# A change to a kernel

A Trainium2 kernel in raw Bass. Each change is traced through the code before it is run; then its result is given, and at the end why.

## The inputs

From the reference program:

~~~python
kernel_name = 'mk_audio_tower_d2_tok_audfeat768_r4_478e80'
~~~

The reference program's inputs, by name, type and shape:

~~~text
x: float32 [32, 125, 192]
L0_attn_W_qkv: float32 [192, 576]
L0_attn_W_proj: float32 [192, 192]
L0_attn_b_proj: float32 [192]
L0_attn_proj_mat: float32 [44, 16]
L0_ffn_Wqk: float32 [192, 384]
L0_ffn_bqk: float32 [384]
L0_ffn_Wv: float32 [3, 192, 64]
L0_ffn_bv: float32 [3, 64]
L0_ffn_conv_w: float32 [64, 1, 3]
L0_ffn_conv_b: float32 [64]
L0_ffn_glob: float32 [4, 64]
L0_ffn_pos_bias: float32 [64, 64]
L0_ffn_Wg1: float32 [192, 32]
L0_ffn_bg1: float32 [32]
L0_ffn_Wg2: float32 [32, 3]
L0_ffn_bg2: float32 [3]
L0_ffn_Wp: float32 [192, 192]
L0_ffn_bp: float32 [192]
L1_attn_w_qkv: float32 [576, 192]
L1_attn_b_qkv: float32 [576]
L1_attn_w_proj: float32 [192, 192]
L1_attn_b_proj: float32 [192]
L1_ffn_Wg: float32 [192, 8]
L1_ffn_W1: float32 [8, 192, 768]
L1_ffn_b1: float32 [8, 768]
L1_ffn_W2: float32 [8, 768, 192]
L1_ffn_b2: float32 [8, 192]
~~~

## The kernel

This version passes the check below. Parts that the changes do not touch are left out, as marked.

~~~python
from contextlib import ExitStack
import numpy as np
import concourse.bass as bass
from concourse import mybir
F32 = mybir.dt.float32
BF16 = mybir.dt.bfloat16
I32 = mybir.dt.int32
U32 = mybir.dt.uint32
ALU = mybir.AluOpType
ACT = mybir.ActivationFunctionType
AX = mybir.AxisListType.X
SEQS, SEQ_IN, D = 32, 125, 192
T = 64
P = 128
TOKENS = SEQS * T
TILES = TOKENS // P
NU = 4
TURNS = TILES // NU
C = D // 2
H, HD = 12, 16
HC = H // 2
M = 44
FEPS = 1e-4
LNEPS = 1e-5
E3, HD3 = 3, 64
EX, FF = 8, 768
FT = FF // P
# ... lines 28 to 32 left out
for _name, _cols in (("a_qkv", 2 * 3 * D), ("feat", HC * M), ("a_out", 2 * D), ("f_qk", 2 * 2 * D), ("f_v", 2 * D),
                     ("f_g1", 2 * 32), ("f_g2", E3), ("f_out", 2 * D), ("conv", 4), ("l_qkv", 2 * 3 * D),
                     ("l_out", 2 * D), ("m_g", 2 * EX)):
    _W[_name] = (_n, _n + _cols)
    _n += _cols
NW = _n
# ... lines 39 to 45 stand in the diff
    _n += _cols
NK = _n
def shape_constants():
    k = np.zeros((P, NK), np.float32)
    def put(name, rows, value):
        a, b = _K[name]
# ... lines 52 to 57 stand in the diff
    for h in range(HC):
        blk[16 * h:16 * h + 16, h] = HD ** -0.25
    put("block", C, blk.reshape(C, -1))
# ... lines 61 to 72 left out
    cos, sin = np.cos(fr.astype(np.float64)), np.sin(fr.astype(np.float64))
    cos, sin = np.tile(cos, (2, 1)), np.tile(sin, (2, 1))
    cos = np.concatenate([cos, cos], -1)
# ... lines 76 to 86 left out
def audio_tower(nc, x, weights, consts, pos_bias, w1, w2, b2, out):
    ctx = ExitStack()
    with ctx:
        def sb(name, shape, dt=F32):
            return ctx.enter_context(nc.sbuf_tensor(name, shape, dt))
        def each(name, shape, dt=F32):
            return [sb(f"{name}{u}", shape, dt) for u in range(NU)]
        def sem(name):
            return ctx.enter_context(nc.semaphore(name))
# ... lines 96 to 101 left out
        W = sb("weights_sb", [C + 1, NW])
        K = sb("consts_sb", [P, NK])
        def wv(name, c=None, rows=C):
            a, b = _W[name]
            if c is not None:
                n = (b - a) // 2
                a, b = a + c * n, a + c * n + n
            return W[0:rows, a:b]
        def kc(name, rows=P):
            return K[0:rows, _K[name][0]:_K[name][1]]
        ident = kc("ident")
        feat = wv("feat")
        bf_ident = sb("bf_ident", [P, P], BF16)
        bf_causal = sb("bf_causal", [P, P], BF16)
# ... lines 116 to 129 stand in the diff
        actT = each("actT", [C + 1, 2 * P])
        xnT = each("xnT", [C + 1, 2 * P])
        rows = each("rows", [P, 3 * D])
        hs = [r[:, 0:D] for r in rows]
        xn = [r[:, D:2 * D] for r in rows]
# ... lines 135 to 141 stand in the diff
        def cut(start, n):
            return [shared[:, NU * start + u * n:NU * start + (u + 1) * n] for u in range(NU)]
        big_a = cut(0, FF)
        k1 = cut(FF, H * M)
        pad = cut(FF + H * M, 6 * P)
# ... lines 147 to 155 left out
        g1T = each("g1T", [33, P])
        rsm = sb("router_small", [P, 192])
        gate = sb("gate", [P, TILES])
        slots = sb("slots", [P, TILES], U32)
# ... lines 160 to 166 stand in the diff
            xT_ps xT_sb sc_ps nmx p_sb pT_ps pT_sb px_ps hstore xstore kT_ps v_ps k_sb vbd dash_ps kd
# ... lines 168 to 174 stand in the diff
        r_diff, r_exp, r_onehot, r_count, r_slots = (sem(n) for n in ("r_diff", "r_exp", "r_onehot", "r_count", "r_slots"))
        scattered, gathered, out_row, out_done = sem("scattered"), [sem(f"gathered{j}") for j in range(4)], sem("out_row"), sem("out_done")
        Z = {n: ev("m_" + n) for n in "xT_ps xT_sb h_ps h_sb hT_ps hT_sb y_ps y_sb".split()}
        Z.update({n: ev_dma("m_" + n) for n in ("x_in", "y_out")})
        block = ctx.enter_context(nc.Block())
        def bank(u, b):
            return ps[:, 2 * u + b, :]
        def banks(u, a, b):
            return ps[:, 2 * u + a:2 * u + b, :]
# ... lines 184 to 189 left out
        def stage_counts(eng, i):
            return [[[eng.snap(i * (3 * NU) + (before + NU * r + u + 1)) for u in range(NU)] for r in range(3)] for before in (0, TILES)]
        def v_rows(u, b, par):
            return bank(u, 1)[T * b:T * b + T, 0:D].rearrange("p (c r d) -> p c r d", c=HC, r=2)[:, :, par, :]
        def v_place(u, b, par):
            return vl[u][T * par:T * par + T, :].rearrange("p (b c r d) -> p b c r d", b=2, c=HC, r=2)[:, b, :, par, 0:HD]
        def features(pe, u):
            for half in range(2):
                pe.matmul(bank(u, half)[:, 0:HC * M], qkT[u][:, half * P:half * P + P], feat[:, :], start=True, stop=True)
            for half in range(2):
                last = pe.matmul(bank(u, 1)[:, 264 + HC * half:264 + HC * half + HC], qksq[u][:, half * P:half * P + P], kc("diag", C),
                                 start=True, stop=True)
# ... lines 202 to 207 left out
        def _(sp):
            sp.dma_start(K[:, :], consts).then_inc(consts_in, 16)
            sp.dma_start(W[:, 0:NW_A], weights[:, 0:NW_A]).then_inc(wa_in, 16)
            xt = x.rearrange("(t p) d -> t p d", p=P)
            with sp.Fori(0, TURNS) as i:
                n1 = turn(sp, i)
                for u in range(NU):
                    sp.wait_ge(S["px_ps"][u], n1[u])
# ... lines 216 to 224 stand in the diff
                sp.dma_start(xn[u][:, :], xst[u]).then_inc(Z["x_in"][u], 16)
            with sp.Fori(0, SLOT_TILES // NU - 1) as i:
                n1 = turn(sp, i)
                for u in range(NU):
                    sp.wait_ge(Z["xT_ps"][u], n1[u])
                    sp.dma_start(xn[u][:, :], xst[bass.ds(NU * i + u + NU, 1)].rearrange("o p d -> (o p) d")).then_inc(Z["x_in"][u], 16)
                for u in range(NU):
                    sp.wait_ge(Z["y_sb"][u], n1[u] + CREDIT)
                    sp.dma_start(yst[bass.ds(NU * i + u, 1)].rearrange("o p d -> (o p) d"), att[u][:, :]).then_inc(Z["y_out"][u], 16)
            for u in range(NU):
                sp.wait_ge(Z["y_sb"][u], CREDIT + SLOT_TILES - NU + u + 1)
                sp.dma_start(yst[SLOT_TILES - NU + u], att[u][:, :]).then_inc(Z["y_out"][u], 16)
# ... lines 237 to 242 left out
        def _(act):
# ... lines 244 to 249 left out
            with act.Fori(0, TURNS) as i:
# ... lines 251 to 254 left out
                for u in range(NU):
                    act.wait_ge(S["nmx"][u], n1[u])
                    act.activation(att[u][:, 0:P], bank(u, 1)[:, 0:P], ACT.Exp, scale=D ** -0.5, bias=small[u][:, 1:2],
                                   accum_out=small[u][:, 2:3]).then_inc(S["p_sb"][u], 1)
# ... lines 259 to 268 left out
            with act.Fori(0, TURNS) as i:
# ... lines 270 to 282 left out
                for u in range(NU):
                    act.wait_ge(S["q1T_ps"][u], n1[u])
                    act.activation(big_a[u][0:2 * M, :].rearrange("p (b n) -> p b n", b=2), banks(u, 0, 2)[0:2 * M, :, 0:3 * P],
                                   ACT.Copy, bias=FEPS).then_inc(S["q1T_sb"][u], 1)
                def output_stage(r):
                    for u in range(NU):
                        act.wait_ge(S["attT_ps"][u], m[r][u])
                        act.activation(actT[u][0:C, :], bank(u, 1)[0:C, 0:2 * P], ACT.Copy).then_inc(S["attT_sb"][u], 1)
                    for u in range(NU):
                        act.wait_ge(S["xnT_ps"][u], l[r][u])
                        act.activation(xnT[u][0:C, :], bank(u, 0)[0:C, 0:2 * P], ACT.Copy).then_inc(S["xnT_sb"][u], 1)
                output_stage(0)
                for u in range(NU):
                    act.wait_ge(S["fqk_ps"][u], n1[u])
                    act.activation(g1T[u][0:32, :], bank(u, 0)[0:32, 3 * P:4 * P], ACT.Relu).then_inc(S["g1_sb"][u], 1)
                    act.activation(big_a[u][0:HD3, 0:3 * P], bank(u, 0)[0:HD3, 0:3 * P], ACT.Copy).then_inc(S["qf_sb"][u], 1)
# ... lines 299 to 316 stand in the diff
                    act.activation(big_a[u][:, 0:2 * D], bank(u, 0)[:, 0:2 * D], ACT.Copy).then_inc(S["lqk_sb"][u], 1)
                    act.wait_ge(S["lv_ps"][u], n1[u])
                    for par in range(2):
                        last = act.activation(v_place(u, 0, par), v_rows(u, 0, par), ACT.Copy)
# ... lines 321 to 328 stand in the diff
                for u in range(NU):
                    act.wait_ge(S["lpT_ps"][u], n1[u])
                    act.activation(big_a[u][:, :].rearrange("p (b n) -> p b n", b=2), banks(u, 0, 2)[:, :, 0:3 * P],
                                   ACT.Copy).then_inc(S["lpT_sb"][u], 1)
                output_stage(2)
            act.wait_ge(r_diff, 1)
            act.activation(big_b[2][:, P:2 * P], big_b[2][:, 0:P], ACT.Exp).then_inc(r_exp, 1)
            with act.Fori(0, SLOT_TILES // NU) as i:
                n1 = turn(act, i)
                for u in range(NU):
                    act.wait_ge(Z["h_ps"][u], n1[u])
                    act.activation(big_b[u][:, :].rearrange("p (b n) -> p b n", b=2), banks(u, 0, 2)[:, :, 0:FF // 2],
                                   ACT.Silu).then_inc(Z["h_sb"][u], 1)
        @block.tensor
        def _(pe):
# ... lines 344 to 347 left out
            def transposes(dst_bank, rows, src, cols, n, at=0, stride=P):
                for c in range(n):
                    last = pe.transpose(dst_bank[0:cols, at + stride * c:at + stride * c + rows], src[:, c * cols:(c + 1) * cols], ident)
                return last
# ... lines 352 to 395 left out
            with pe.Fori(0, TURNS) as i:
# ... lines 397 to 428 left out
                def output_stage(r, w):
# ... lines 430 to 435 left out
                    for u in range(NU):
                        pe.wait_ge(S["xnr"][u], l[r][u])
                        transposes(bank(u, 0), P, xn[u], C, 2).then_inc(S["xnT_ps"][u], 1)
# ... lines 439 to 448 left out
                                             xnT[u][0:k, c * P:c * P + P], start=c == 0, stop=c == 1)
                    last.then_inc(S["fqk_ps"][u], 1)
                    project(bank(u, 1)[:, 0:D], xnT[u], "f_v", True).then_inc(S["fv_ps"][u], 1)
                for u in range(NU):
                    pe.wait_ge(S["g1_sb"][u], n1[u])
                    pe.wait_ge(S["vf_sb"][u], n1[u])
                    pe.matmul(bank(u, 1)[:, D:D + E3], g1T[u][:, :], wv("f_g2", rows=33), start=True, stop=True).then_inc(S["gl_ps"][u], 1)
                for u in range(NU):
                    pe.wait_ge(S["qf_sb"][u], n1[u])
                    pe.wait_ge(S["kf_sb"][u], n1[u])
                    for e in (1, 2, 0):
                        if e == 0:
                            pe.wait_ge(S["conv"][u], n1[u])
                        q = qc[u][:, :] if e == 0 else big_a[u][0:HD3, e * P:e * P + P]
                        dst = bank(u, 0)[:, e * P:e * P + P]
# ... lines 464 to 468 left out
                    last.then_inc(S["fs_ps"][u], 1)
                for u in range(NU):
                    pe.wait_ge(S["fp_sb"][u], n1[u])
                    transposes(bank(u, 1), P, big_b[u], P, 3).then_inc(S["fpT_ps"][u], 1)
# ... lines 473 to 479 left out
                for u in range(NU):
# ... lines 481 to 484 left out
                    last.then_inc(S["lqk_ps"][u], 1)
                    for c in range(2):
                        k = C + c
                        last = pe.matmul(bank(u, 1)[:, 0:D], xnT[u][0:k, c * P:c * P + P], wv("l_qkv", c, k)[:, 2 * D:3 * D], start=c == 0, stop=c == 1)
                    last.then_inc(S["lv_ps"][u], 1)
                for u in range(NU):
# ... lines 491 to 512 stand in the diff
                    for b in range(2):
                        last = transposes(bank(u, b), P, big_c[u][:, b * 3 * P:(b + 1) * 3 * P], P, 3)
                    last.then_inc(S["lpT_ps"][u], 1)
                for u in range(NU):
                    pe.wait_ge(S["lpT_sb"][u], n1[u])
# ... lines 518 to 521 left out
                    last.then_inc(S["lo_ps"][u], 1)
                output_stage(2, "l_out")
                for u in range(NU):
                    pe.wait_ge(S["xnT_sb"][u], l[2][u])
                    project(bank(u, 1)[:, 0:EX], xnT[u], "m_g", False).then_inc(S["lg_ps"][u], 1)
            pe.wait_ge(r_onehot, 1)
            pe.matmul(bank(0, 0)[:, 0:P], kc("triu"), big_b[2][:, 4 * P:5 * P], start=True, stop=True)
# ... lines 529 to 535 stand in the diff
                expert = [pe.value_load(tile_ex[0:1, bass.ds(NU * i + u, 1)], min_val=0, max_val=EX - 1) for u in range(NU)]
                for u in range(NU):
                    pe.wait_ge(Z["x_in"][u], x_n)
                    transposes(bank(u, 0), P, xn[u], C, 2).then_inc(Z["xT_ps"][u], 1)
                for u in range(NU):
                    pe.wait_ge(Z["xT_sb"][u], n1[u])
                    pe.wait_ge(Z["y_sb"][u], n1[u])
# ... lines 543 to 547 left out
                    last.then_inc(Z["h_ps"][u], 1)
                for u in range(NU):
                    pe.wait_ge(Z["h_sb"][u], n1[u])
                    for b in range(2):
                        last = transposes(bank(u, b), P, big_b[u][:, b * 3 * P:(b + 1) * 3 * P], P, 3)
# ... lines 553 to 562 stand in the diff
            count = [0]
            base = [0]
            def mark(ins):
                count[0] += 1
                ins.then_inc(vstep, 1)
                return count[0]
            def after(step):
                dve.wait_ge(vstep, base[0] + step)
            def loop_base(eng_i, before, per_turn):
                base[0] = dve.snap(eng_i * per_turn + before)
# ... lines 573 to 579 stand in the diff
                dve.memset(g1T[u][32:33, :], 1.0)
                dve.memset(vf[u][:, :], 1.0)
            dve.wait_ge(consts_in, 16)
            dve.tensor_copy(bf_ident[:, :], ident)
            dve.tensor_copy(bf_causal[:, :], kc("causal"))
            dve.tensor_copy(bf_half[:, :], kc("half", 2))
            dve.tensor_copy(bf_split[:, :], kc("split", 2))
# ... lines 587 to 610 stand in the diff
            def dash(u):
                return banks(u, 0, 2)[:, :, 0:HC * M].rearrange("p b (h n) -> p b h n", h=HC)
            STEPS_A = 6 * NU
            with dve.Fori(0, TURNS) as i:
                n1 = turn(dve, i)
                loop_base(i, 0, STEPS_A)
                for u in range(NU):
# ... lines 618 to 620 left out
                    dve.tensor_scalar(small[u][:, 1:2], small[u][:, 0:1], -D ** -0.5, None, ALU.mult).then_inc(S["nmx"][u], 1)
                for u in range(NU):
                    dve.wait_ge(S["pT_ps"][u], n1[u])
                    dve.tensor_copy(big_b[u][:, 0:P], bank(u, 0)[:, 2 * P:3 * P]).then_inc(S["pT_sb"][u], 1)
# ... lines 625 to 632 left out
                    dve.tensor_scalar(hs[u][:, :], bank(u, 1)[:, P:P + D], small[u][:, 3:4], None, ALU.mult).then_inc(S["hrow"][u], 1)
                layernorm(n1, token_row)
                for u in range(NU):
                    dve.wait_ge(S["v_ps"][u], n1[u])
                    for b in range(2):
                        dst = vbd_all[T * b:T * b + T, bass.ds(NU * i + u, 1), :].rearrange("p o (c b r d) -> p (o c) b r d", c=HC, b=2, r=2)
                        last = dve.tensor_copy(dst[:, :, b, :, 0:HD], bank(u, 1)[T * b:T * b + T, 320:512].rearrange("p (c r d) -> p c r d", c=HC, r=2))
                    last.then_inc(S["vbd"][u], 1)
                for u in range(NU):
# ... lines 642 to 645 left out
                    minus_norms(u, kd_all[:, bass.ds(NU * i + u, 1), :].rearrange("p o n -> p (o n)"), small[u][:, 20:32]).then_inc(S["kd"][u], 1)
                assert count[0] == STEPS_A, count
            before = TURNS * STEPS_A
            base[0] = 0
            dve.wait_ge(vstep, before)
            dve.reduce_max(kmax[:, 0:1], kmx_all[:, :], AX).then_inc(k_max, 1)
            dve.wait_ge(k_maxall, 1)
            dve.tensor_scalar(kmax[:, 2:3], kmax[:, 1:2], -1.0, None, ALU.mult).then_inc(k_negmax, 1)
            dve.wait_ge(wb_in, 32)
# ... lines 655 to 661 stand in the diff
                loop_base(i, before, STEPS_B)
                for u in range(NU):
                    dve.wait_ge(S["kv_ps"][u], n1[u] + CREDIT)
                    dve.wait_ge(S["store"][u], n1[u])
                    dve.tensor_tensor(kvs[u][:, :].rearrange("p (c n) -> p c n", c=HC), bank(u, 1)[0:2 * M, 0:408].rearrange("p (c n) -> p c n", c=HC),
                                      kc("kvmask", 2 * M).unsqueeze(1).broadcast_to([2 * M, HC, 68]), ALU.mult).then_inc(S["kv_sb"][u], 1)
                for u in range(NU):
# ... lines 669 to 673 left out
                    minus_norms(u, qe[u][:, :], small[u][:, 32:44]).then_inc(S["qe"][u], 1)
                for u in range(NU):
# ... lines 676 to 680 left out
                    for b in range(2):
                        rows = slice(T * b, T * b + T)
# ... lines 683 to 685 left out
                def output_stage(r):
                    def row(u):
# ... lines 688 to 692 left out
                        dve.tensor_tensor(hs[u][:, :], bank(u, 1)[:, 2 * P:2 * P + D], old, ALU.add).then_inc(S["hrow"][u], 1)
                    layernorm(l[r], row)
                output_stage(0)
# ... lines 696 to 703 stand in the diff
                    after(mark(dve.tensor_scalar(qc[u][:, :], q, conv_w(1), conv_w(3), ALU.mult, ALU.add)))
                    after(mark(dve.scalar_tensor_tensor(out=y2[:, :, 1:T], in0=q2[:, :, 0:T - 1], scalar=conv_w(0), in1=y2[:, :, 1:T],
# ... lines 706 to 762 stand in the diff
                                      small[u][:, 57:60].unsqueeze(2).broadcast_to([P, E3, HD3]), ALU.mult).then_inc(S["attr"][u], 1)
                output_stage(1)
                for u in range(NU):
                    dve.wait_ge(S["lv_ps"][u], n1[u])
# ... lines 767 to 772 stand in the diff
                    mx = small[u][:, 20:32].rearrange("p (b h) -> p b h", b=2)
                    a = mark(dve.tensor_reduce(mx, sc, AX, ALU.max))
                    after(a)
                    dve.tensor_tensor(big_c[u][:, :].rearrange("p (b h n) -> p b h n", b=2, h=HC), sc,
                                      mx.unsqueeze(3).broadcast_to([P, 2, HC, T]), ALU.subtract).then_inc(S["pl"][u], 1)
                for u in range(NU):
                    dve.wait_ge(S["lo_ps"][u], n1[u])
# ... lines 780 to 782 left out
                    dve.tensor_tensor(att[u][:, :].rearrange("p (h d) -> p h d", h=H), lo[:, :, 0:HD],
                                      small[u][:, 20:32].unsqueeze(2).broadcast_to([P, H, HD]), ALU.mult).then_inc(S["attr"][u], 1)
# ... lines 785 to 787 left out
                    dve.tensor_copy(lg_all[:, bass.ds(NU * i + u, 1), :].rearrange("p o n -> p (o n)"), bank(u, 1)[:, 0:EX]).then_inc(S["lg"][u], 1)
# ... lines 789 to 791 left out
            def step(ins):
# ... lines 793 to 815 left out
            for sh in (1, 2, 4, 8):
                dst = te(big_b[0], k + 1)
# ... lines 818 to 837 left out
            dve.tensor_copy(slots[:, :], s16[0]).then_inc(r_slots, 1)
            past = big_b[1][:, 0:SLOT_TILES * EX].rearrange("p (s e) -> p s e", e=EX)
            step(dve.tensor_tensor(past, src.unsqueeze(1).broadcast_to([P, SLOT_TILES, EX]),
                                   kc("slot").unsqueeze(2).broadcast_to([P, SLOT_TILES, EX]), ALU.is_le))
# ... lines 842 to 849 stand in the diff
                for u in range(NU):
                    dve.wait_ge(Z["hT_ps"][u], n1[u])
                    dve.tensor_copy(big_c[u][:, :].rearrange("p (b n) -> p b n", b=2), banks(u, 0, 2)[:, :, 0:3 * P]).then_inc(Z["hT_sb"][u], 1)
# ... lines 853 to 859 stand in the diff
                                         op0=ALU.mult, op1=ALU.add).then_inc(out_row, 1)
        @block.gpsimd
        def _(pool):
            pool.wait_ge(consts_in, 16)
            pool.memset(vbd_all, 0.0).then_inc(pstep, 1)
            for u in range(NU):
                pool.memset(pad[u][:, :], 0.0).then_inc(pstep, 1)
                pool.memset(vl[u][:, :], 0.0).then_inc(pstep, 1)
            pool.wait_ge(pstep, 1 + 2 * NU)
# ... lines 869 to 877 left out
            def rstd(u, value):
                pool.wait_ge(S["mv"][u], value[u])
                pool.tensor_tensor(stats[u][:, 11:12], stats[u][:, 9:10], kc("eps")[:, 0:1], ALU.add).then_inc(S["var_eps"][u], 1)
                pool.wait_ge(S["var_eps"][u], value[u])
                pool.tensor_tensor(stats[u][:, 10:11], stats[u][:, 11:12], kc("eps")[:, 1:2], ALU.pow).then_inc(S["rstd"][u], 1)
            with pool.Fori(0, TURNS) as i:
# ... lines 884 to 886 left out
                for u in range(NU):
                    pool.wait_ge(S["hrow"][u], n1[u])
                    pool.tensor_copy(h_all[:, bass.ds(NU * i + u, 1), :].rearrange("p o d -> p (o d)"), hs[u][:, :]).then_inc(S["hstore"][u], 1)
                for u in range(NU):
                    pool.wait_ge(S["xnT_sb"][u], n1[u])
                    pool.tensor_copy(x_all[0:C, bass.ds(NU * i + u, 1), :].rearrange("p o d -> p (o d)"), xnT[u][0:C, :]).then_inc(S["xstore"][u], 1)
            pool.wait_ge(k_max, 1)
            pool.partition_all_reduce(kmax[:, 1:2], kmax[:, 0:1], P, bass.bass_isa.ReduceOp.max).then_inc(k_maxall, 1)
            pool.wait_ge(zero_out, 16)
            before = 1 + 2 * NU
            ROPE_STEPS = NU
            with pool.Fori(0, TURNS) as i:
                n1 = turn(pool, i)
                m, l = stage_counts(pool, i)
                rbase = pool.snap(i * ROPE_STEPS + before)
                for u in range(NU):
                    pool.wait_ge(S["k1e"][u], n1[u])
                    pool.tensor_tensor(k1[u][:, :], k1[u][:, :], kc("eps")[:, 2:3].broadcast_to([P, H * M]), ALU.add).then_inc(S["k1"][u], 1)
                for u in range(NU):
                    rstd(u, l[0])
                for u in range(NU):
                    rstd(u, l[1])
                for u in range(NU):
                    pool.wait_ge(S["lqk_sb"][u], n1[u])
                    src = big_a[u][:, 0:2 * D].rearrange("p (h r d) -> p h r d", r=2, d=8)
                    sin = kc("sin").rearrange("p (h r d) -> p h r d", r=2, d=8)
                    sw = big_b[u][:, 0:2 * D].rearrange("p (h r d) -> p h r d", r=2, d=8)
                    for r in range(2):
# ... lines 915 to 924 stand in the diff
                for u in range(NU):
                    pool.wait_ge(S["xnr"][u], l[2][u])
                    pool.tensor_copy(h_all[:, bass.ds(NU * i + u, 1), :].rearrange("p o d -> p (o d)"), hs[u][:, :])
                    pool.tensor_copy(x_all[:, bass.ds(NU * i + u, 1), 0:D].rearrange("p o d -> p (o d)"), xn[u][:, :]).then_inc(S["store"][u], 1)
            pool.wait_ge(zero_out, 16)
            pool.wait_ge(r_slots, 1)
            pool.wait_ge(S["store"][1], CREDIT + TILES)
# ... lines 932 to 934 left out
            for u in range(NU):
                pool.wait_ge(Z["y_out"][u], CREDIT + 16 * (SLOT_TILES // NU))
# ... lines 937 to 941 left out
def chunks(w, bias=None):
    n = w.shape[1]
    o = np.zeros((C + 1, 2, n), np.float32)
    o[:C, 0], o[:C, 1] = w[:C], w[C:]
    if bias is not None:
        o[C, 1] = bias
    return o.reshape(C + 1, 2 * n)
def kernel(**inputs):
# ... lines 950 to 955 left out
    def put(name, value):
        lo, hi = _W[name]
# ... lines 958 to 963 stand in the diff
    put("f_qk", chunks(by_expert(a["L0_ffn_Wqk"]), by_expert(a["L0_ffn_bqk"])))
    put("f_v", chunks(a["L0_ffn_Wv"].transpose(1, 0, 2).reshape(D, D), a["L0_ffn_bv"].reshape(-1)))
    put("f_g1", chunks(a["L0_ffn_Wg1"], a["L0_ffn_bg1"]))
# ... lines 967 to 973 stand in the diff
    pos[:T, :T] = pos[T:, T:] = a["L0_ffn_pos_bias"]
    w1 = np.concatenate([chunks(a["L1_ffn_W1"][e], a["L1_ffn_b1"][e]) for e in range(EX)], 1)
# ... lines 976 to 985 left out
~~~

## The check

Each version is built for the chip and then run in the instruction-level simulator with its race detector on. The run must end, and the outputs must be finite and agree with the reference within bounds. A version can fail by a data race, a semaphore race, a deadlock, NaN or inf, wrong values, a read of memory that it has not written, or a refusal by the build. The simulator fills memory that was never written with NaN and refuses most reads of bytes that still belong to an earlier tile. The race detector takes semaphore waits and drains, with what follows from them, as order. Queue order serves between TensorE's matmuls and transposes, except in the row-tile case below; on another engine it does not order a compute instruction's write after an earlier compute instruction's read, whatever the distance. It also counts as data races, when nothing orders them, two engines on one PSUM bank and 32-partition quadrant, reads included; two matmuls from different row tiles of one tiling mode into one bank and quadrant; and two Pool instructions in which different Q7 cores both read or both write the same 16 partitions, the cores being counted from each operand's start partition. A wait on an engine's compute instruction covers its earlier compute instructions. Most reads of SBUF or PSUM bytes last written under another tensor's name are refused, padding included.

## Change 1, to the kernel above

~~~diff
--- before.py
+++ after.py
@@ -39,7 +39,7 @@
 NW_A = _W["feat"][1]
 _K = {}
 _n = 0
-for _name, _cols in (("ident", P), ("half", P), ("split", P), ("block", HC * M), ("diag", HC), ("causal", P),
+for _name, _cols in (("ident", P), ("fold", T), ("half", P), ("split", P), ("block", HC * M), ("diag", HC), ("causal", P),
                      ("kvmask", 68), ("cos", 2 * D), ("sin", 2 * D), ("triu", P), ("eidx", E3), ("eord", EX),
                      ("thr", TILES), ("slot", SLOT_TILES), ("eps", 3)):
     _K[_name] = (_n, _n + _cols)
@@ -52,6 +52,7 @@
         k[:rows, a:b] = value
     put("ident", P, np.eye(P))
     seq = np.arange(P) // T
+    put("fold", P, np.tile(np.eye(T), (2, 1)))
     put("half", 2, np.stack([seq == 0, seq == 1]))
     put("split", 2, BIG * np.stack([seq == 1, seq == 0]))
     blk = np.zeros((C, HC, M))
@@ -116,14 +117,13 @@
         bf_half = sb("bf_half", [2, P], BF16)
         bf_split = sb("bf_split", [2, P], BF16)
         bias_mask = sb("bias_mask", [P, P])
-        ones_row = sb("ones_row", [1, P])
         h_all = sb("h_all", [P, TILES, D])
         x_all = sb("x_all", [P, TILES, 2 * P])
         stash = sb("stash", [P, TILES * (H * M + HC * 68)])
         kd_all = stash[:, 0:TILES * H * M].rearrange("p (t n) -> p t n", t=TILES)
         vbd_all = stash[:, TILES * H * M:].rearrange("p (t n) -> p t n", t=TILES)
         w1_sb = stash[:, 0:EX * 2 * FF]
-        b2_sb = W[0:1, 0:EX * D]
+        b2_sb = stash[:, EX * 2 * FF:EX * (2 * FF + D)]
         kmx_all = sb("kmx_all", [P, TILES])
         kmax = sb("kmax", [P, 4])
         lg_all = sb("lg_all", [P, TILES, EX])
@@ -135,7 +135,8 @@
         att = [r[:, 2 * D:3 * D] for r in rows]
         kvs = [r[0:2 * M, 0:HC * 68] for r in rows]
         stats = each("stats", [P, 16])
-        small = each("small", [P, 64])
+        small_all = sb("small", [P, NU, 64])
+        small = [small_all[:, u, :] for u in range(NU)]
         big_b = each("big_b", [P, FF])
         big_c = each("big_c", [P, FF])
         shared = sb("shared", [P, NU * (FF + H * M + 6 * P + 2 * HC * 34)])
@@ -160,7 +161,7 @@
         tile_ex = sb("tile_ex", [P, SLOT_TILES], I32)
         ps = ctx.enter_context(nc.psum_tensor("ps", [P, 8, 512], F32))
         consts_in, wa_in, wb_in, moe_in = sem("consts_in"), sem("wa_in"), sem("wb_in"), sem("moe_in")
-        w1_in, zero_out = sem("w1_in"), sem("zero_out")
+        w1_in, b2_in, zero_out = sem("w1_in"), sem("b2_in"), sem("zero_out")
         setup_v, setup_pe, ready, ready_p = sem("setup_v"), sem("setup_pe"), sem("ready"), sem("ready_p")
         x_in = ev_dma("x_in")
         S = {n: ev(n) for n in """
@@ -168,7 +169,7 @@
             hrow mv var_eps rstd xnr xnT_ps xnT_sb attr attT_ps attT_sb pr_ps
             k1e k1 qT_ps q_sb kv_ps qd_ps kv_sb qe qx q1T_ps q1T_sb num_ps
             fqk_ps fv_ps g1_sb qf_sb vf_sb kf_sb conv gl_ps gs ge gp gep fs_ps nf fp_sb fpT_ps fpT_sb fo_ps
-            lqk_ps lv_ps lqk_sb lv_a lv_d rope lT_ps lT_sb ls_half ls_ps pl px lpT_ps lpT_sb lo_ps store lg_ps lg
+            lqk_ps lv_ps lqk_sb lv_a lv_d rope lT_ps lk_ps lT_sb lk_sb ls_half ls_ps pl px lpT_ps lpT_sb lo_ps store lg_ps lg
             """.split()}
         k_max, k_maxall, k_negmax = sem("k_max"), sem("k_maxall"), sem("k_negmax")
         vstep, pstep = sem("vstep"), sem("pstep")
@@ -216,9 +217,9 @@
                     sp.dma_start(xin[u][:, :], xt[bass.ds(NU * i + u, 1)].rearrange("o p d -> (o p) d")).then_inc(x_in[u], 16)
             sp.wait_ge(S["kv_ps"][0], CREDIT + TILES)
             sp.dma_start(w1_sb[0:C + 1, :], w1).then_inc(w1_in, 16)
+            sp.dma_start(b2_sb, b2.broadcast_to([P, EX * D])).then_inc(b2_in, 16)
             sp.wait_ge(S["lg"][0], CREDIT + TILES)
             sp.dma_start(w2_sb, w2).then_inc(moe_in, 16)
-            sp.dma_start(b2_sb, b2).then_inc(moe_in, 16)
             sp.wait_ge(scattered, 16 * TILES)
             xst, yst = (a.rearrange("(t p) d -> t p d", p=P) for a in (xs_dram, ys_dram))
             for u in range(NU):
@@ -299,18 +300,16 @@
                     act.wait_ge(S["fv_ps"][u], n1[u])
                     act.activation(vf[u][:, :].rearrange("p (e n) -> p e n", e=E3)[:, :, 0:HD3],
                                    bank(u, 1)[:, 0:D].rearrange("p (e n) -> p e n", e=E3), ACT.Copy).then_inc(S["vf_sb"][u], 1)
-                for u in range(NU):
-                    act.wait_ge(S["gs"][u], n1[u])
-                    act.activation(small[u][:, 8:11], small[u][:, 4:7], ACT.Exp, accum_out=small[u][:, 11:12]).then_inc(S["ge"][u], 1)
-                for u in range(NU):
-                    act.wait_ge(S["gp"][u], n1[u])
-                    act.activation(small[u][:, 16:19], small[u][:, 12:15], ACT.Exp).then_inc(S["gep"][u], 1)
+                act.wait_ge(S["gs"][0], n1[NU - 1])
+                act.activation(small_all[:, :, 8:11], small_all[:, :, 4:7], ACT.Exp).then_inc(S["ge"][0], NU)
                 for u in range(NU):
                     act.wait_ge(S["nf"][u], n1[u])
                     for e in range(E3):
                         last = act.activation(big_b[u][:, e * P:e * P + P], bank(u, 0)[:, e * P:e * P + P], ACT.Exp,
                                               scale=HD3 ** -0.5, bias=small[u][:, 36 + e:37 + e])
                     last.then_inc(S["fp_sb"][u], 1)
+                act.wait_ge(S["gp"][0], n1[NU - 1])
+                act.activation(small_all[:, :, 16:19], small_all[:, :, 12:15], ACT.Exp).then_inc(S["gep"][0], NU)
                 output_stage(1)
                 for u in range(NU):
                     act.wait_ge(S["lqk_ps"][u], n1[u])
@@ -321,8 +320,7 @@
                     last.then_inc(S["lv_a"][u], 1)
                 for u in range(NU):
                     act.wait_ge(S["lT_ps"][u], n1[u])
-                    act.activation(big_b[u][:, :].rearrange("p (b n) -> p b n", b=2), banks(u, 0, 2)[:, :, 0:3 * P],
-                                   ACT.Copy).then_inc(S["lT_sb"][u], 1)
+                    act.activation(big_b[u][:, 0:3 * P], bank(u, 0)[:, 0:3 * P], ACT.Copy).then_inc(S["lT_sb"][u], 1)
                 for u in range(NU):
                     act.wait_ge(S["pl"][u], n1[u])
                     act.activation(big_c[u][:, :], big_c[u][:, :], ACT.Exp).then_inc(S["px"][u], 1)
@@ -491,22 +489,23 @@
                     pe.wait_ge(S["rope"][u], n1[u])
                     pe.wait_ge(S["lv_a"][u], n1[u])
                     pe.wait_ge(S["lv_d"][u], n1[u])
-                    for s in range(2):
-                        last = transposes(bank(u, s), P, pad[u][:, s * 3 * P:(s + 1) * 3 * P], P, 3)
-                    last.then_inc(S["lT_ps"][u], 1)
+                    transposes(bank(u, 0), P, pad[u][:, 0:3 * P], P, 3).then_inc(S["lT_ps"][u], 1)
+                    for g in range(3):
+                        last = pe.matmul(bank(u, 1)[:, g * T:g * T + T], pad[u][:, (3 + g) * P:(4 + g) * P], kc("fold"), start=True, stop=True)
+                    last.then_inc(S["lk_ps"][u], 1)
                 for half in range(2):
                     for u in range(NU):
                         if half == 0:
                             pe.wait_ge(S["lT_sb"][u], n1[u])
+                            pe.wait_ge(S["lk_sb"][u], n1[u])
                         else:
                             pe.wait_ge(S["ls_half"][u], n1[u])
                         for j in (half, 2 + half):
                             for g in range(3):
-                                for b in range(2):
-                                    q = big_b[u][32 * j:32 * j + 32, g * P + b * T:g * P + b * T + T]
-                                    k = big_b[u][32 * j:32 * j + 32, (3 + g) * P + b * T:(3 + g) * P + b * T + T]
-                                    at = (j % 2 * 3 + g) * T
-                                    last = pe.matmul(bank(u, j // 2)[b * T:b * T + T, at:at + T], q, k, start=True, stop=True)
+                                q = big_b[u][32 * j:32 * j + 32, g * P:g * P + P]
+                                k = big_b[u][32 * j:32 * j + 32, 3 * P + g * T:3 * P + g * T + T]
+                                at = (j % 2 * 3 + g) * T
+                                last = pe.matmul(bank(u, j // 2)[:, at:at + T], q, k, start=True, stop=True)
                         last.then_inc(S["ls_half" if half == 0 else "ls_ps"][u], 1)
                 for u in range(NU):
                     pe.wait_ge(S["px"][u], n1[u])
@@ -529,7 +528,7 @@
             pe.matmul(bank(0, 1)[:, 0:P], big_b[3][:, 0:P], big_b[2][:, 4 * P:5 * P], start=True, stop=True).then_inc(r_count, 1)
             pe.wait_ge(r_slots, 2)
             pe.wait_ge(w1_in, 16)
-            pe.wait_ge(moe_in, 32)
+            pe.wait_ge(moe_in, 16)
             with pe.Fori(0, SLOT_TILES // NU) as i:
                 n1 = turn(pe, i)
                 x_n = pe.snap(i * 16 + 16)
@@ -553,10 +552,9 @@
                     last.then_inc(Z["hT_ps"][u], 1)
                 for u in range(NU):
                     pe.wait_ge(Z["hT_sb"][u], n1[u])
-                    pe.matmul(bank(u, 1)[:, 0:D], ones_row[:, :], b2_sb[0:1, bass.ds(expert[u] * D, D)], start=True, stop=False)
                     for f in range(FT):
                         last = pe.matmul(bank(u, 1)[:, 0:D], big_c[u][:, f * P:f * P + P], w2_sb[:, bass.ds(expert[u] * (FT * D) + f * D, D)],
-                                         start=False, stop=f == FT - 1)
+                                         start=f == 0, stop=f == FT - 1)
                     last.then_inc(Z["y_ps"][u], 1)
         @block.vector
         def _(dve):
@@ -573,7 +571,6 @@
                 count[0] = 0
             give_credit(dve, [S[n][0] for n in ("kd", "hstore", "xstore", "store", "lg", "px_ps", "kv_ps")])
             give_credit(dve, [Z["y_sb"][0], *Z["y_out"]])
-            dve.memset(ones_row[:, :], 1.0)
             for u in range(NU):
                 dve.memset(actT[u][C:C + 1, :], 1.0)
                 dve.memset(xnT[u][C:C + 1, :], 1.0)
@@ -587,24 +584,26 @@
             dve.wait_ge(wa_in, 16)
             dve.tensor_tensor(feat[:, :], wv("feat"), kc("block", C), ALU.mult).then_inc(ready, 1)
             def layernorm(value, new_row):
-                st = {}
-                for s in range(NU + 3):
-                    if s < NU:
-                        new_row(s)
-                    if 0 <= s - 1 < NU:
-                        u = s - 1
-                        dve.wait_ge(S["hrow"][u], value[u])
-                        st[u] = mark(dve.bn_stats(stats[u][:, 0:6], hs[u][:, :]))
-                    if 0 <= s - 2 < NU:
-                        u = s - 2
-                        after(st[u])
-                        mark(dve.memset(stats[u][:, 15:16], 0.0))
-                        dve.bn_aggr(stats[u][:, 8:10], stats[u][:, 0:6]).then_inc(S["mv"][u], 1)
-                    if 0 <= s - 3 < NU:
-                        u = s - 3
-                        dve.wait_ge(S["rstd"][u], value[u])
-                        dve.tensor_scalar(xn[u][:, :], hs[u][:, :], stats[u][:, 8:9], stats[u][:, 10:11],
-                                          ALU.subtract, ALU.mult).then_inc(S["xnr"][u], 1)
+                def statistics(u):
+                    dve.wait_ge(S["hrow"][u], value[u])
+                    return mark(dve.bn_stats(stats[u][:, 0:6], hs[u][:, :]))
+                def aggregate(u, step):
+                    after(step)
+                    mark(dve.memset(stats[u][:, 15:16], 0.0))
+                    dve.bn_aggr(stats[u][:, 8:10], stats[u][:, 0:6]).then_inc(S["mv"][u], 1)
+                def normalize(u):
+                    dve.wait_ge(S["rstd"][u], value[u])
+                    dve.tensor_scalar(xn[u][:, :], hs[u][:, :], stats[u][:, 8:9], stats[u][:, 10:11],
+                                      ALU.subtract, ALU.mult).then_inc(S["xnr"][u], 1)
+                new_row(0)
+                for u in range(NU):
+                    step = statistics(u)
+                    if u + 1 < NU:
+                        new_row(u + 1)
+                    aggregate(u, step)
+                    if u >= 1:
+                        normalize(u - 1)
+                normalize(NU - 1)
             def minus_norms(u, dst, shift):
                 return dve.tensor_tensor(dst.rearrange("p (b h n) -> p b h n", b=2, h=HC), dash(u),
                                          shift.rearrange("p (b h) -> p b h", b=2).unsqueeze(3).broadcast_to([P, 2, HC, M]), ALU.subtract)
@@ -655,7 +654,13 @@
             dve.scalar_tensor_tensor(out=bias_mask[:, :], in0=bias_mask[:, :], scalar=HD3 ** 0.5, in1=kc("causal"),
                                      op0=ALU.mult, op1=ALU.add).then_inc(ready, 1)
             dve.wait_ge(S["hstore"][0], CREDIT + TILES)
-            STEPS_B = 25 * NU
+            def gm(at):
+                return small_all[:, :, at:at + 1]
+            def g3(at):
+                return small_all[:, :, at:at + E3]
+            def ge3(at):
+                return gm(at).broadcast_to([P, NU, E3])
+            STEPS_B = 16 * NU + 12
             with dve.Fori(0, TURNS) as i:
                 n1 = turn(dve, i)
                 m, l = stage_counts(dve, i)
@@ -696,8 +701,6 @@
                 for u in range(NU):
                     dve.wait_ge(S["fqk_ps"][u], n1[u])
                     dve.tensor_copy(big_a[u][0:HD3, 3 * P:6 * P], bank(u, 0)[HD3:P, 0:3 * P]).then_inc(S["kf_sb"][u], 1)
-                st = {}
-                for u in range(NU):
                     dve.wait_ge(S["qf_sb"][u], n1[u])
                     q = big_a[u][0:HD3, 0:P]
                     q2, y2 = (a.rearrange("p (b t) -> p b t", b=2) for a in (q, qc[u][:, :]))
@@ -706,57 +709,42 @@
                                                         op0=ALU.mult, op1=ALU.add)))
                     dve.scalar_tensor_tensor(out=y2[:, :, 0:T - 1], in0=q2[:, :, 1:T], scalar=conv_w(2), in1=y2[:, :, 0:T - 1],
                                              op0=ALU.mult, op1=ALU.add).then_inc(S["conv"][u], 1)
-                for u in range(NU):
-                    dve.wait_ge(S["gl_ps"][u], n1[u])
-                    st[u] = mark(dve.reduce_max(small[u][:, 7:8], bank(u, 1)[:, D:D + E3], AX))
-                for u in range(NU):
-                    after(st[u])
-                    dve.tensor_scalar(small[u][:, 4:7], bank(u, 1)[:, D:D + E3], small[u][:, 7:8], None, ALU.subtract).then_inc(S["gs"][u], 1)
-                for u in range(NU):
-                    dve.wait_ge(S["fs_ps"][u], n1[u])
-                    st[u] = mark(dve.tensor_reduce(small[u][:, 33:36], bank(u, 0)[:, 0:3 * P].rearrange("p (e n) -> p e n", e=E3), AX, ALU.max))
-                for u in range(NU):
-                    after(st[u])
-                    dve.tensor_scalar(small[u][:, 36:39], small[u][:, 33:36], -HD3 ** -0.5, None, ALU.mult).then_inc(S["nf"][u], 1)
-                for u in range(NU):
-                    dve.wait_ge(S["ge"][u], n1[u])
-                    st[u] = mark(dve.reciprocal(small[u][:, 15:16], small[u][:, 11:12]))
-                for u in range(NU):
-                    after(st[u])
-                    dve.tensor_scalar(small[u][:, 12:15], small[u][:, 8:11], small[u][:, 15:16], None, ALU.mult).then_inc(S["gp"][u], 1)
-                for u in range(NU):
-                    dve.wait_ge(S["gp"][u], n1[u])
-                    st[u] = mark(dve.tensor_reduce(small[u][:, 40:41], small[u][:, 12:15], AX, ALU.min))
-                for u in range(NU):
-                    after(st[u])
-                    st[u] = mark(dve.scalar_tensor_tensor(out=small[u][:, 41:44], in0=small[u][:, 12:15], scalar=small[u][:, 40:41], in1=kc("eidx"),
-                                                          op0=ALU.is_equal, op1=ALU.mult))
-                for u in range(NU):
-                    after(st[u])
-                    st[u] = mark(dve.reduce_max(small[u][:, 44:45], small[u][:, 41:44], AX))
-                for u in range(NU):
-                    after(st[u])
-                    dve.wait_ge(S["gep"][u], n1[u])
-                    st[u] = mark(dve.scalar_tensor_tensor(out=small[u][:, 46:49], in0=small[u][:, 41:44], scalar=small[u][:, 44:45],
-                                                          in1=small[u][:, 16:19], op0=ALU.not_equal, op1=ALU.mult))
-                for u in range(NU):
-                    after(st[u])
-                    st[u] = mark(dve.reduce_sum(small[u][:, 49:50], small[u][:, 46:49], AX))
-                for u in range(NU):
-                    after(st[u])
-                    st[u] = mark(dve.reciprocal(small[u][:, 50:51], small[u][:, 49:50]))
-                for u in range(NU):
-                    after(st[u])
-                    st[u] = mark(dve.tensor_scalar(small[u][:, 51:54], small[u][:, 46:49], small[u][:, 50:51], None, ALU.mult))
-                weight_step = dict(st)
+                gl = ps[:, :, D:D + E3].rearrange("p (u b) e -> p u b e", b=2)[:, :, 1, :]
+                dve.wait_ge(S["gl_ps"][0], n1[NU - 1])
+                after(mark(dve.tensor_reduce(gm(7), gl, AX, ALU.max)))
+                dve.tensor_tensor(g3(4), gl, ge3(7), ALU.subtract).then_inc(S["gs"][0], NU)
+                st = {}
+                for u in range(NU + 1):
+                    if u < NU:
+                        dve.wait_ge(S["fs_ps"][u], n1[u])
+                        st[u] = mark(dve.tensor_reduce(small[u][:, 33:36], bank(u, 0)[:, 0:3 * P].rearrange("p (e n) -> p e n", e=E3), AX, ALU.max))
+                    if u > 0:
+                        after(st[u - 1])
+                        dve.tensor_scalar(small[u - 1][:, 36:39], small[u - 1][:, 33:36], -HD3 ** -0.5, None, ALU.mult).then_inc(S["nf"][u - 1], 1)
+                dve.wait_ge(S["ge"][0], n1[NU - 1])
+                after(mark(dve.tensor_reduce(gm(11), g3(8), AX, ALU.add)))
+                after(mark(dve.reciprocal(gm(15), gm(11))))
+                dve.tensor_tensor(g3(12), g3(8), ge3(15), ALU.mult).then_inc(S["gp"][0], NU)
+                dve.wait_ge(S["gp"][0], n1[NU - 1])
+                after(mark(dve.tensor_reduce(gm(40), g3(12), AX, ALU.min)))
+                after(mark(dve.tensor_tensor(g3(41), g3(12), ge3(40), ALU.is_equal)))
+                after(mark(dve.tensor_tensor(g3(45), g3(41), kc("eidx").unsqueeze(1).broadcast_to([P, NU, E3]), ALU.mult)))
+                after(mark(dve.tensor_reduce(gm(44), g3(45), AX, ALU.max)))
+                left_out = mark(dve.tensor_tensor(g3(41), g3(45), ge3(44), ALU.not_equal))
                 for u in range(NU):
                     dve.wait_ge(S["fpT_ps"][u], n1[u])
                     dve.tensor_copy(big_c[u][:, 0:3 * P], bank(u, 1)[:, 0:3 * P]).then_inc(S["fpT_sb"][u], 1)
+                dve.wait_ge(S["gep"][0], n1[NU - 1])
+                after(left_out)
+                after(mark(dve.tensor_tensor(g3(48), g3(41), g3(16), ALU.mult)))
+                after(mark(dve.tensor_reduce(gm(60), g3(48), AX, ALU.add)))
+                after(mark(dve.reciprocal(gm(61), gm(60))))
+                weights_done = mark(dve.tensor_tensor(g3(51), g3(48), ge3(61), ALU.mult))
                 for u in range(NU):
                     dve.wait_ge(S["fo_ps"][u], n1[u])
                     fo = bank(u, 0)[:, 0:195].rearrange("p (e n) -> p e n", e=E3)
                     a = mark(dve.reciprocal(small[u][:, 54:57], fo[:, :, HD3]))
-                    after(a)
+                    after(a if u else max(a, weights_done))
                     a = mark(dve.tensor_tensor(small[u][:, 57:60], small[u][:, 54:57], small[u][:, 51:54], ALU.mult))
                     after(a)
                     dve.tensor_tensor(att[u][:, :].rearrange("p (e n) -> p e n", e=E3), fo[:, :, 0:HD3],
@@ -767,6 +755,9 @@
                     for par in range(2):
                         last = dve.tensor_copy(v_place(u, 1, par), v_rows(u, 1, par))
                     last.then_inc(S["lv_d"][u], 1)
+                for u in range(NU):
+                    dve.wait_ge(S["lk_ps"][u], n1[u])
+                    dve.tensor_copy(big_b[u][:, 3 * P:3 * P + 3 * T], bank(u, 1)[:, 0:3 * T]).then_inc(S["lk_sb"][u], 1)
                 for u in range(NU):
                     dve.wait_ge(S["ls_ps"][u], n1[u])
                     sc = banks(u, 0, 2)[:, :, 0:6 * T].rearrange("p b (h n) -> p b h n", h=HC)
@@ -842,8 +833,11 @@
             step(dve.tensor_reduce(rsm[:, 128:128 + SLOT_TILES], past, AX, ALU.add))
             step(dve.tensor_scalar(rsm[:, 160:160 + SLOT_TILES], rsm[:, 128:128 + SLOT_TILES], float(EX - 1), None, ALU.min))
             dve.tensor_copy(tile_ex[:, :], rsm[:, 160:160 + SLOT_TILES]).then_inc(r_slots, 1)
+            dve.wait_ge(r_slots, 2)
+            dve.wait_ge(b2_in, 16)
             with dve.Fori(0, SLOT_TILES // NU) as i:
                 n1 = turn(dve, i)
+                expert = [dve.value_load(tile_ex[0:1, bass.ds(NU * i + u, 1)], min_val=0, max_val=EX - 1) for u in range(NU)]
                 for u in range(NU):
                     dve.wait_ge(Z["xT_ps"][u], n1[u])
                     dve.tensor_copy(xnT[u][0:C, :], bank(u, 0)[0:C, 0:2 * P]).then_inc(Z["xT_sb"][u], 1)
@@ -853,7 +847,7 @@
                 for u in range(NU):
                     dve.wait_ge(Z["y_ps"][u], n1[u])
                     dve.wait_ge(Z["y_out"][u], i * 16 + CREDIT)
-                    dve.tensor_copy(att[u][:, :], bank(u, 1)[:, 0:D]).then_inc(Z["y_sb"][u], 1)
+                    dve.tensor_tensor(att[u][:, :], bank(u, 1)[:, 0:D], b2_sb[:, bass.ds(expert[u] * D, D)], ALU.add).then_inc(Z["y_sb"][u], 1)
             for t in range(TILES):
                 dve.wait_ge(gathered[t % 4], 16 * (t // 4 + 1))
                 dve.scalar_tensor_tensor(out=h_all[:, t, :], in0=y_rows(t), scalar=gate[:, t:t + 1], in1=h_all[:, t, :],
@@ -915,10 +909,10 @@
                         pool.tensor_tensor(sw[:, :, r, :], src[:, :, 1 - r, :], sin[:, :, r, :], ALU.mult)
                     pool.tensor_tensor(big_b[u][:, 2 * D:4 * D], big_a[u][:, 0:2 * D], kc("cos"), ALU.mult).then_inc(pstep, 1)
                     pool.wait_ge(pstep, rbase + (1 + u))
-                    for s in range(2):
-                        dst = pad[u][:, s * 3 * P:(s + 1) * 3 * P].rearrange("p (g j n) -> p g j n", g=3, j=4)[:, :, :, 0:HD]
-                        a, b = (big_b[u][:, o + s * D:o + (s + 1) * D].rearrange("p (j g d) -> p g j d", j=4, g=3) for o in (0, 2 * D))
-                        last = pool.tensor_tensor(dst, a, b, ALU.add)
+                    for b in range(2):
+                        rows = slice(T * b, T * b + T)
+                        last = pool.tensor_tensor(pad[u][rows, :].rearrange("p (h b d) -> p h b d", h=2 * H, b=2)[:, :, b, :],
+                                                  *(big_b[u][rows, o:o + 2 * D].rearrange("p (h d) -> p h d", h=2 * H) for o in (0, 2 * D)), ALU.add)
                     last.then_inc(S["rope"][u], 1)
                 for u in range(NU):
                     rstd(u, l[2])
@@ -958,6 +952,10 @@
         wts[:value.shape[0], lo:hi] = value
     def by_expert(v):
         return v.reshape(v.shape[:-1] + (2, E3, HD3)).swapaxes(-3, -2).reshape(v.shape)
+    def by_group(v):
+        v = v.copy()
+        v[..., :2 * D] = v[..., :2 * D].reshape(v.shape[:-1] + (2, 4, 3, HD)).swapaxes(-3, -2).reshape(v.shape[:-1] + (2 * D,))
+        return v
     put("a_qkv", chunks(a["L0_attn_W_qkv"]))
     put("feat", np.tile(a["L0_attn_proj_mat"].T, (HC, HC)))
     put("a_out", chunks(a["L0_attn_W_proj"], a["L0_attn_b_proj"]))
@@ -967,7 +965,7 @@
     put("f_g2", np.concatenate([a["L0_ffn_Wg2"], a["L0_ffn_bg2"][None]], 0))
     put("f_out", chunks(a["L0_ffn_Wp"], a["L0_ffn_bp"]))
     put("conv", np.concatenate([a["L0_ffn_conv_w"][:, 0, :], a["L0_ffn_conv_b"][:, None]], 1))
-    put("l_qkv", chunks(a["L1_attn_w_qkv"].T, a["L1_attn_b_qkv"]))
+    put("l_qkv", chunks(by_group(a["L1_attn_w_qkv"].T), by_group(a["L1_attn_b_qkv"])))
     put("l_out", chunks(a["L1_attn_w_proj"].T, a["L1_attn_b_proj"]))
     put("m_g", chunks(a["L1_ffn_Wg"]))
     pos = np.zeros((P, P), np.float32)
~~~

### Trace

1. The diff, hunk by hunk.
- `_K`, `shape_constants`: new constant `fold`, [128, 64], two stacked identities.
- Allocations: `ones_row` goes; `b2_sb` moves into `stash`; `small` becomes slices of `small_all` [P, 4, 64].
- New semaphores `b2_in`, `lk_ps`, `lk_sb`.
- SP: `b2` is loaded as a broadcast before the `lg` wait; `moe_in` gets one DMA.
- ScalarE: `ge` and `gep` Exps batched over u; `lT_sb` copies bank 0 only.
- TensorE: k side of `pad` folded by matmul into `bank(u, 1)`; score matmuls write 128 partitions; `moe_in` wait 16; bias matmul removed, `start=f == 0`.
- VectorE: `layernorm` reordered; `STEPS_B = 16 * NU + 12`; `kf` and conv loops merged; gate arithmetic batched; `lk_sb` copy; `value_load`, bias add.
- Pool: rope written into `pad` by sequence half.
- Host: `by_group` permutes q/k columns.

2. Does the `b2` DMA land on live `stash` bytes? Columns 12288 to 13824 (8·2·768, plus 8·192); `stash` has 16·(528+408) = 14976. `kd_all` ends at 8448, so these columns lie in `vbd_all`. The old `w1_sb` (0 to 12288) covers `vbd_all` columns too. The DMA follows `sp.wait_ge(S["kv_ps"][0], CREDIT + TILES)`; `kv_ps` is the TensorE result whose 408 columns match a `vbd_all` tile. The readers of `vbd_all` in the second loop are left out; the printed wait is the last `kv_ps` count. The DMA writes under `stash`, and VectorE reads it after `dve.wait_ge(b2_in, 16)`. `moe_in` now carries `w2` alone, so 16 is its full count.

3. Semaphore indexing. `n1[NU - 1]` on `S["gs"][0]` and `then_inc(..., NU)` fit one counter per name counting 4i+u+1, as `stage_counts` (`NU * r + u + 1`) and `CREDIT + TILES` on index 0 show. `turn` and `ev` are left out. Turn 0: `gs` jumps 0 to 4, wait 4. Turn 1: 8. Turn 3: 16. Each of `gs`, `ge`, `gp`, `gep` has a single incrementing instruction per turn, and the wait is on the exact value.

4. Mark count. Old gate block marks per u: max, fs reduce, reciprocal, min, stt, max, stt, sum, reciprocal, weights = 10, of which 9 are now batched: 25 − 9 = 16 per u. New batched marks: gm(7), gm(11), gm(15), gm(40), g3(41), g3(45), gm(44), `left_out`, g3(48), gm(60), gm(61), `weights_done` = 12. That is 16·4 + 12 = 76, matching. `layernorm` still marks twice per u.

5. `layernorm` order: row0, stats0, row1, aggr0, stats1, row2, aggr1, norm0, stats2, row3, aggr2, norm1, stats3, aggr3, norm2, norm3. `statistics` waits `hrow`, incremented by a `new_row` earlier in the stream. `normalize(u-1)` waits `rstd`, which Pool raises after `mv[u-1]`, already issued. `mv` and `xnr` rise in u order. `new_row(u+1)` needs TensorE's projection for u+1, and the printed `xnr` waits on TensorE stand in a later u loop. No cycle.

6. Batched gate reads. `gl` is columns 192:195 of banks 1, 3, 5, 7. `gl_ps` at 4i+4 covers all four matmuls; TensorE waited `vf_sb` for each u first, so ScalarE's bank 1 reads are over. Could TensorE write bank 1 meanwhile? Next bank 1 write is the `fpT` transposes, after `fp_sb[u]`, which follows ScalarE's wait on `gs` (the last `gl` read). The `fs` matmuls write bank 0 only. One PSUM input per instruction holds.

7. Column overlaps in `small_all`: 41:44 one-hot, 44 max, 45:48, 48:51, 51:54, 60, 61, all below 64. `left_out` rewrites 41:44 after the g3(45) step read it; `after` on that mark closes it. `g3(48)` reads 16:19 after `gep`. `g3(12)` is read after `dve.wait_ge(S["gp"][0], ...)`. `small[u][:, 51:54]` is read after `after(max(a, weights_done))`: at u=0, a = weights_done+1, and a wait covers earlier instructions. Values: not_equal(one-hot·eidx, max)·exp, normalised, as before. `qe`'s shift 32:44 belongs to the next turn, ordered through `attr`. ScalarE's next-turn writes to 8:11 and 16:19 follow `gs` and `gp`.

8. Deadlock from the moved `gep`? ScalarE: `gs`, ge, `nf[u]`, fp, `gp`, gep. VectorE: gs, nf, wait `ge`, gp, `fpT_ps`, wait `gep`. `fpT_ps` needs `fp_sb`, which needs only `nf`. Every wait has its producer earlier. The merged `kf`/conv loop waits `qf_sb[u]`, which needs only `fqk_ps[u]`; both engines read `bank(u, 0)`: VectorE partitions 64:128, ScalarE 0:64, different quadrants.

9. Rope layout. `pad` is 768 = 24 heads · 2 · 16. Rows 0:64 write b=0 slots, rows 64:128 b=1; other slots keep the startup zeros of `pool.memset(pad...)`. All three operands of each instruction start at the same partition (0 or 64), and the two touch disjoint partitions. Could cores counted from start 64 clash with earlier instructions? The earlier writes to `big_b` are separated by `pool.wait_ge(pstep, rbase + (1 + u))`; the reads of `big_b[u]` rows 64:128 are by this instruction alone, the earlier ones reading `big_a` and constants. Next turn's accesses follow `rope`-dependent waits, and `pad` rows 64:128 are always written from start 64.

10. Head order. `by_group` turns (j, g) into (g, j): new head 4g+j is old head 3j+g, 16 columns kept whole; `sin` uses a per-head (r, d=8) view. Block g column 32j+16b+d. Transposed q: partition (j, b, d), token t, nonzero only for b = t//64. Fold: out[m, n] = pad[n, m] + pad[64+n, m], one term zero, giving k of sequence b at key n. Score for query t sums its own sequence only. Destination `bank(u, j // 2)`, column (j%2·3+g)·64: head 3j+g, unchanged. Shapes: K=128, M=128, N=64; scores K=32 at rows 32j, M=128.

11. New PSUM traffic. Fold matmuls write `bank(u, 1)[:, 0:192]` after `lv_a` and `lv_d`, the last readers there. VectorE's `lk_sb` copy reads bank 1 while ScalarE reads bank 0. Its write to `big_b[u][:, 384:576]` follows Pool's reads through `rope` and `lk_ps`. Scores wait `lT_sb` and `lk_sb`. Row tiles: half 0 puts j=0 in bank 0, j=2 in bank 1; half 1 waits `ls_half[u]`. Each matmul is its own start/stop group; clearing bits leaves data, per the Trainium skill, PSUM — Partial Sum Buffer.

12. MoE tail. `value_load` of `tile_ex` follows `dve.wait_ge(r_slots, 2)`; both increments come from VectorE. The add has one PSUM input, an SBUF slice of 192 columns at expert·192 ≤ 1344. `start=f == 0` opens the group the removed bias matmul opened; no wait went with it. SBUF grows by 256 bytes for `fold` and loses 512 for `ones_row`.

13. Weighing. No printed line gives a fault. The riskiest new accesses are the `b2` DMA into `vbd_all` columns, closed by the `kv_ps` wait at `CREDIT + TILES`, and the fold matmul into bank 1, closed by the `lv_a` and `lv_d` waits. Residual risk lies in the half-partition Pool writes and builder acceptance of the register offset on VectorE. The forecast is a pass.

Verdict before the run: it passes the check (chance of passing: 66 in 100).

### Result

The version failed with a data race.

~~~text
RaceCondition: Serialization hazard (Pool instruction with Q7 core 0 reading SBUF partitions 64-79 then Pool instruction with Q7 core 4 reading SBUF partitions 64-79): the earlier instruction is Pool instruction #121 and engine Pool is only synchronized with Pool instructions through #119 when the current instruction issues; two Q7 cores both reading, or both writing, the same 16 SBUF partitions at the same time can corrupt data and hang the Pool engine (seen on trn2 hardware). Make the Pool engine wait for the earlier instruction's completion before it issues the current one.
Earlier instruction:
I-3269 :  PL TensorTensor out=[dt.float32@shared_set+638032:[[9888, 64], [32, 24], [1, 16]]] in=[dt.float32@big_b0_set+49152:[[768, 64], [1, 384]], dt.float32@big_b0_set+49536:[[768, 64], [1, 384]]] op=AluOpType.add  update:S[rope]++1
Current instruction:
I-3271 :  PL TensorTensor wait:S[lqk_sb]>=R[Pool_tmp_3199] out=[dt.float32@big_b1_set:[[768, 128], [16, 24], [1, 8]]] in=[dt.float32@shared_set+776:[[9888, 128], [16, 24], [1, 8]], dt.float32@consts_sb_set+1298:[[1864, 128], [16, 24], [1, 8]]] op=AluOpType.mult 
~~~

## Trying a fix

The message pairs I-3269, the rope add on `pad` rows 64:128 for u=0, with I-3271, the first `sin` multiply for u=1. The add starts at partition 64, so core 0 reads `big_b` partitions 64-79. The multiply spans 128 partitions from 0, so core 4 reads 64-79 of `big_a` and `sin`. `pool.wait_ge(pstep, rbase + (1 + u))` covers Pool through #119; adds #120 and #121 follow, and the wait on `lqk_sb` covers neither. The change's `rows = slice(T * b, T * b + T)` set it off: the old adds used all partitions. A repair can complete the upper add before the next full-height Pool instruction. One wait on `rope` after each u also covers the same slip after u=3, before `rstd(u, l[2])`. The two adds use disjoint partitions and need none between them.

~~~diff
--- before.py
+++ after.py
@@ -915,4 +915,5 @@
                                                   *(big_b[u][rows, o:o + 2 * D].rearrange("p (h d) -> p h d", h=2 * H) for o in (0, 2 * D)), ALU.add)
                     last.then_inc(S["rope"][u], 1)
+                    pool.wait_ge(S["rope"][u], n1[u])
                 for u in range(NU):
                     rstd(u, l[2])
~~~

Pool now waits for its own `rope` increment at `n1[u]`, the count TensorE already uses, so both half-height adds are complete before any later Pool instruction. The `pstep` wait still covers the instructions before them. The increment precedes the wait, so no deadlock arises, and no step count changes. Hidden faults remain possible in the folded scores, the batched gate or VectorE's register offset, though the printed orders there hold. Chance of passing: 84 in 100.

The patched version passed the check.

The pass confirms that with Pool waiting on `rope` after each u the check finds no race, and it found no further fault; the patched version was not run on a chip. The patch cures the fault. It gives up the overlap of the two adds with Pool's next instruction, where that of the upper add was the hazard, and keeps the whole change. The try was wrong that the same slip stands after u=3: `rstd(u, l[2])` first waits for `mv` at `l[2]`, which VectorE raises after its `ls_ps` waits, and TensorE raises `ls_ps` only after waiting for `rope` of every u. The order was there already, so the wait after u=3 is not needed.

## Why change 1 failed

The rule comes from the check: two unordered Pool instructions may not have different cores both read, or both write, the same 16 partitions, whatever the tensors. Before the change the rope adds started at partition 0, as the multiplies do, so the cores matched. The message says that such a pair can corrupt data and hang the Pool engine, as seen on trn2. The Trainium skill, GPSIMD Engine Reference, agrees that consecutive Pool instructions are no barrier between cores.

The trace in hindsight. Step 9 raised the rule and closed it wrongly: "the reads of `big_b[u]` rows 64:128 are by this instruction alone, the earlier ones reading `big_a` and constants". It assumed that the clash needs a shared tensor, while the check speaks of the same 16 partitions. It also looked backwards ("clash with earlier instructions?") and then jumped to the next turn, skipping the next trip of `for u in range(NU)`. Writing out Pool's stream across two trips would have shown that nothing there waits on `rope`, directly or through another engine.

"`pad` rows 64:128 are always written from start 64" is false too: `pool.memset(pad[u][:, :], 0.0)` writes them from 0, ordered by the `pstep` wait. Step 13's "No printed line gives a fault" is false, since both Pool instructions of the pair are printed; it named the half-partition writes only as residual risk, while the reported clash is between reads. The counts of steps 2, 4 and 12 hold, and the patched version passed with those parts of the change untouched.

To carry over. When a change adds a Pool instruction or alters the partition at which an operand starts, compare it with the Pool instructions before and after it, the next loop trip included, by partition range and start partition rather than by tensor. Where different cores both read, or both write, the same 16 partitions, look for a wait by Pool that covers the earlier instruction, directly or through another engine.
